# A change to a kernel

A Trainium2 kernel in raw Bass. Each change is traced through the code before it is run; then its result is given, and at the end why.

## The inputs

From the reference program:

~~~python
kernel_name = 'mk_seq_postln_d1_jaxref_r4_c45933'
_drawn_inputs = setup_inputs
def setup_inputs(seed: int=0):
    np.random.seed(seed)
    _w = jnp.asarray
    def _L0_attn_setup():
        import jax, jax.numpy as jnp
        import numpy as np
        K_FACTOR = 0.5
        key = jax.random.key(seed)
        k1, k2, k3, k4 = jax.random.split(key, 4)
        B, S, H, I = (1, 512, 1024, 2752)
        x = jax.random.normal(k1, (B, S, H), dtype=jnp.float32)
        w_gate = jax.random.normal(k2, (I, H), dtype=jnp.float32) * 0.02
        w_up = jax.random.normal(k3, (I, H), dtype=jnp.float32) * 0.02
        w_down = jax.random.normal(k4, (H, I), dtype=jnp.float32) * 0.02
        return {'x': x, 'w_gate': w_gate, 'w_up': w_up, 'w_down': w_down}
    _L0_attn_in = _L0_attn_setup()
    def _L0_ffn_setup():
        import jax, jax.numpy as jnp
        import numpy as np
        LORA_SCALING = 1.0 / 2.0
        def _qlora_linear(x, wq, A, B):
            w = jnp.tile(wq, (1, 4))
            base = x @ w.T
            lora = x @ A.T @ B.T
            return base + lora * LORA_SCALING
        key = jax.random.key(seed)
        ks = jax.random.split(key, 10)
        d, h, r = (1024, 2752, 2)
        return {'x': jax.random.normal(ks[0], (16, 1, d), dtype=jnp.float32), 'w1q': jax.random.normal(ks[1], (h, d // 4), dtype=jnp.float32) * 0.02, 'a1': jax.random.normal(ks[2], (r, d), dtype=jnp.float32) * 0.02, 'b1': jax.random.normal(ks[3], (h, r), dtype=jnp.float32) * 0.02, 'w3q': jax.random.normal(ks[4], (h, d // 4), dtype=jnp.float32) * 0.02, 'a3': jax.random.normal(ks[5], (r, d), dtype=jnp.float32) * 0.02, 'b3': jax.random.normal(ks[6], (h, r), dtype=jnp.float32) * 0.02, 'w2q': jax.random.normal(ks[7], (d, h // 4), dtype=jnp.float32) * 0.02, 'a2': jax.random.normal(ks[8], (r, h), dtype=jnp.float32) * 0.02, 'b2': jax.random.normal(ks[9], (d, r), dtype=jnp.float32) * 0.02}
    _L0_ffn_in = _L0_ffn_setup()
    _d = {'L0_attn_x': _L0_attn_in['x'], 'L0_attn_w_gate': _L0_attn_in['w_gate'], 'L0_attn_w_up': _L0_attn_in['w_up'], 'L0_attn_w_down': _L0_attn_in['w_down'], 'L0_ffn_w1q': _L0_ffn_in['w1q'], 'L0_ffn_a1': _L0_ffn_in['a1'], 'L0_ffn_b1': _L0_ffn_in['b1'], 'L0_ffn_w3q': _L0_ffn_in['w3q'], 'L0_ffn_a3': _L0_ffn_in['a3'], 'L0_ffn_b3': _L0_ffn_in['b3'], 'L0_ffn_w2q': _L0_ffn_in['w2q'], 'L0_ffn_a2': _L0_ffn_in['a2'], 'L0_ffn_b2': _L0_ffn_in['b2']}
    _x0 = _d['L0_attn_x']
    _d['L0_attn_x'] = jax.random.normal(jax.random.fold_in(jax.random.key(seed), 1), (2, 1024, 1024), dtype=_x0.dtype)
    del _x0
    return _d
def setup_inputs(seed=0):
    import zlib
    import numpy as np
    out = dict(_drawn_inputs(seed))
    spreads = {}
    factors = {'L0_ffn_a1': 8.0,
     'L0_ffn_b1': 8.0,
     'L0_ffn_a3': 8.0,
     'L0_ffn_b3': 8.0,
     'L0_ffn_a2': 8.0,
     'L0_ffn_b2': 8.0}
    for name, (base, spread) in spreads.items():
        noise = np.random.default_rng([zlib.crc32(name.encode()), seed]).standard_normal(out[name].shape)
        drawn = base * np.exp(spread * noise) if base else spread * noise
        out[name] = jnp.asarray(drawn.astype(out[name].dtype))
    for name, factor in factors.items():
        out[name] = (out[name] * factor).astype(out[name].dtype)
    return out
~~~

## The kernel

This version passes the check below. Parts that the changes do not touch are left out, as marked.

~~~python
from contextlib import ExitStack
import concourse.bass as bass
from concourse import mybir
F32 = mybir.dt.float32
F32R = mybir.dt.float32r
I8 = mybir.dt.int8
I16 = mybir.dt.int16
I32 = mybir.dt.int32
ALU = mybir.AluOpType
ACT = mybir.ActivationFunctionType
AX = mybir.AxisListType
RMAX = bass.bass_isa.ReduceOp.max
P = 128
TOK, H, I = 2048, 1024, 2752
TB = 512
NB = TOK // TB
NT = TB // P
KH = H // P
CW = 344
NJ = I // CW
KEEP_FROM = I // 2
NC = -(-I // P)
LASTC = I - (NC - 1) * P
# ... lines 24 to 32 stand in the diff
KQ = HQ // P
IQ = I // Q4
CQ = -(-IQ // P)
LASTQ = IQ - (CQ - 1) * P
R = 2
# ... lines 38 to 44 stand in the diff
    return P if c < CQ - 1 else LASTQ
class Steps:
    def __init__(self, eng, sem):
        self.eng, self.sem, self.base, self.n, self.outer = eng, sem, 0, 0, []
    def mark(self, ins):
        ins.then_inc(self.sem, 1)
        self.n += 1
        return self
    def done(self):
        self.eng.wait_ge(self.sem, self.base + self.n)
    def done_apart(self, passed):
        self.done()
        self.eng.sem_inc(passed, 1)
    def loop(self, i, per):
        self.outer.append((self.base, self.n))
        self.base, self.n = self.base + self.n + i * per, 0
    def end(self, per, count):
        assert self.n == per, (self.n, per)
        base, n = self.outer.pop()
        self.base, self.n = base, n + per * count
def program(nc, xT, xtok, wg, wu, wd, w13, w13t, w2, a13, a2, b1, b3, b2, out):
    x1 = nc.dram_tensor("x1", (NB, P, NT, H), F32, kind="Internal").ap()
    with ExitStack() as ctx:
        def sem(name):
            return ctx.enter_context(nc.semaphore(name))
# ... lines 70 to 74 left out
        at = {"next": start}
        def sb(name, shape, dt, size, offset=None):
            n = size
            for d in shape[1:]:
                n *= d
            o = at["next"] if offset is None else offset
            if offset is None:
                at["next"] = -(-(o + n) // 32) * 32
                assert at["next"] <= start + room, (name, at["next"] - start)
            at[name] = o
            return nc.alloc_sbuf_tensor_at(name, shape, dt, offset=o)
        v = sb("v", [P, NT, I], F32, 4)
        hTh = sb("hTh", [P, NC, TB], F32R, 4)
# ... lines 88 to 102 stand in the diff
        hc = sb("hc", [P, 2, NT], F32, 4)
        le = sb("le", [P, 2, NT], F32, 4)
        qa = sb("qa", [P, 2, NT], F32, 4)
        qb = sb("qb", [P, 2, NT], F32, 4)
# ... lines 107 to 113 stand in the diff
        bad = sb("bad", [P, 1], F32, 4)
        flag = sb("flag", [P, 1], F32, 4)
# ... lines 116 to 124 left out
        over = {"at": at["v"]}
# ... lines 126 to 132 left out
        w2h = put("w2h", [P, CQ, H], F32R)
# ... lines 134 to 136 left out
        a2raw = put("a2raw", [P, Q4, CQ, R], F32)
        a13s = put("a13s", [P, KH, 2 * R], F32)
        keep = put("keep", [P, 2], F32)
        t2s = put("t2s", [P, TB], F32R)
# ... lines 141 to 151 stand in the diff
        xsl = put("xsl", [P, KQ, TB], F32R)
        lg = put("lg", [P, TB], F32R)
        lu = put("lu", [P, TB], F32R)
        th = put("th", [P, TB], F32R)
# ... lines 156 to 163 left out
        over["at"] = over_bt
        braw = put("braw", [P, I + H], F32)
        over["at"] = at["wh"]
        hqh = put("hqh", [P, CQ, TB], F32R)
# ... lines 168 to 174 stand in the diff
        t_done, t_hi, t_lo = sem("t_done"), sem("t_hi"), sem("t_lo")
        d_done, d_evac = sem("d_done"), sem("d_evac")
        probe, signs = sem("probe"), sem("signs")
        bad_ready, flag_ready = sem("bad_ready"), sem("flag_ready")
        x_in, ve_ready, rstd_ready, nb_ready, norm_done, x1_out = (
            sem("x_in"), sem("ve_ready"), sem("rstd_ready"), sem("nb_ready"), sem("norm_done"), sem("x1_out"))
        xa_in = [sem(f"xa_in{i}") for i in range(2)]
        small_in, b_zero, b_in, b_ready, a_ready, keep_ready = (
            sem("small_in"), sem("b_zero"), sem("b_in"), sem("b_ready"), sem("a_ready"), sem("keep_ready"))
        l_fold = sem("l_fold")
        x1t_done, x1t_ready, t1_done, l_ready = sem("x1t_done"), sem("x1t_ready"), sem("t1_done"), sem("l_ready")
        gg_done, uu_done, s_done, h_done, f_done = (
            sem("gg_done"), sem("uu_done"), sem("s_done"), sem("h_done"), sem("f_done"))
# ... lines 188 to 250 stand in the diff
                for c0, n in ((0, CQ - 1), (CQ - 1, 1)):
                    rows = rows_of(c0)
                    sp.dma_start(a2raw[0:rows, q, c0:c0 + n, :],
                                 a2[q * IQ + c0 * P:q * IQ + c0 * P + n * rows, :].rearrange("(c p) r -> p c r", p=rows))\
                        .then_inc(small_in, 16)
            sp.wait_ge(b_zero, 1)
            for g in range(3):
                for i, (src, c0) in enumerate(((b1, 0), (b3, 0), (b2, I), (b2, I))):
                    r0 = 32 * g + R * (i % 2)
                    sp.dma_start(braw[r0:r0 + R, c0:c0 + src.shape[1]], src).then_inc(b_in, 16)
            def load_xa(b):
                sp.wait_ge(x1_out, 16 * NT * (b + 1))
# ... lines 263 to 285 stand in the diff
            load_xa(0)
            load_13(0, range(1, CQ))
            load_y(0)
            with sp.Fori(1, NB) as b:
# ... lines 290 to 293 left out
            sp.wait_ge(out_done, 16 * NT * NB)
        @block.gpsimd
        def _(pool):
# ... lines 297 to 299 left out
                                    pattern=[[-1, P]], channel_multiplier=1).then_inc(consts, 1)
            nc.gpsimd.iota(iota8[:], pattern=[[1, 8]], base=0, channel_multiplier=0,
# ... lines 302 to 323 stand in the diff
                for d in range(4):
                    one(base + ND - 4 + d, d, P if d < 2 else LASTC)
            def flagged(b):
                pool.wait_ge(bad_ready, b + 1)
                pool.sem_inc(passed_pool, 1)
                nc.gpsimd.partition_all_reduce(flag[:, 0:1], bad[:, 0:1], P, RMAX).then_inc(flag_ready, 1)
# ... lines 330 to 351 stand in the diff
            nc.gpsimd.affine_select(out=keep[:, 0:1], in_=keep[:, 0:1], compare_op=ALU.is_ge, fill=0.0, base=R - 1,
                                    pattern=[[0, 1]], channel_multiplier=-1).then_inc(keep_ready, 1)
            nc.gpsimd.affine_select(out=keep[:, 1:2], in_=keep[:, 1:2], compare_op=ALU.is_ge, fill=0.0, base=-R,
                                    pattern=[[0, 1]], channel_multiplier=1).then_inc(keep_ready, 1)
            pool.wait_ge(pe_used, USED2)
            nc.gpsimd.memset(braw[0:LR, :], 0.0).then_inc(b_zero, 1)
            for i, z in enumerate((lg, lu, t2s)):
# ... lines 359 to 365 stand in the diff
                    pool.wait_ge(hh_done, STEPS * b + m + 1)
                    nc.gpsimd.tensor_tensor(h2l[0:rows, m % 2, :], h2[0:rows, m % 2, :],
                                            h2h[0:rows, m % 2, :].bitcast(F32), ALU.subtract).then_inc(hl_done, 1)
                def low_q(c):
                    rows = rows_of(c)
                    pool.wait_ge(qh_done, CQ * b + c + 1)
                    nc.gpsimd.tensor_tensor(hql[0:rows, c, :], fold[0:rows, :], hqh[0:rows, c, :].bitcast(F32),
                                            ALU.subtract).then_inc(ql_done, 1)
# ... lines 374 to 390 left out
            steps_2(NB - 1, True)
            inv_std(2 * NB - 1)
# ... lines 393 to 443 stand in the diff
                        for h in range(2):
                            st.done()
# ... lines 446 to 465 stand in the diff
                    act.wait_ge(t_done, NC * b + c + 1)
                    if c == 0:
                        act.wait_ge(x1_out, 16 * NT * b)
                    nc.scalar.copy(hTh[0:rows, c, :], banks[c % 8][0:rows, :]).then_inc(t_hi, 1)
            def norm(b1, n, dst, sent):
                act.wait_ge(nb_ready, n + 1)
                for t in range(NT):
                    nc.scalar.activation(y[:, t, :], y[:, t, :], ACT.Identity, scale=rstd[:, t:t + 1],
                                         bias=nbias[:, t:t + 1]).then_inc(norm_done, 1)
                for t in range(NT):
# ... lines 476 to 525 stand in the diff
                    act.wait_ge(t1_done, NT * b + t)
                    act.wait_ge(l_fold, NT * b + t)
                for i in range(2):
                    nc.scalar.copy(x1T[:, 4 * i:4 * i + 4, :].rearrange("p k t -> p (k t)"), banks[5 + i][:, :])\
                        .then_inc(x1t_ready, 1)
            def steps_2(b, last):
                def high_h(m):
# ... lines 533 to 536 left out
                    nc.scalar.copy(h2h[0:rows, m % 2, :], h2[0:rows, m % 2, :]).then_inc(hh_done, 1)
                def high_q(c):
                    rows = rows_of(c)
                    act.wait_ge(f_done, CQ * b + c + 1)
                    nc.scalar.copy(hqh[0:rows, c, :], fold[0:rows, :]).then_inc(qh_done, 1)
# ... lines 542 to 563 left out
            nc.scalar.mul(b13[0:LR, :], braw[0:LR, 0:I], LORA).then_inc(b_ready, 1)
            nc.scalar.mul(b2s[0:LR, :], braw[0:LR, I:I + H], LORA).then_inc(b_ready, 1)
# ... lines 566 to 573 left out
        def _(dve):
# ... lines 575 to 583 left out
            def take_gate(b):
                with dve.Fori(0, NJ // 2) as jj:
                    st.loop(jj, 16)
                    for q in range(2):
                        for t in range(NT):
                            dve.wait_ge(g_freed, 8 + 4 * NJ * b + 8 * jj + 4 * q + t + 1)
# ... lines 590 to 599 left out
            def count(b, r):
# ... lines 601 to 605 left out
                dve.wait_ge(signs, ROUNDS * b + r + 1)
# ... lines 607 to 612 left out
            def search(b):
# ... lines 614 to 620 left out
                for r in range(ROUNDS):
# ... lines 622 to 638 left out
                    step(V.tensor_tensor(qa[:, 0, :], qa[:, 0, :], qb[:, 1, :], ALU.mult))
# ... lines 640 to 648 stand in the diff
                        st.done_apart(passed_dve)
                        step(V.max(out=cand[:, 8 * c:8 * c + 8], in_=scr[:]))
                    st.done_apart(passed_dve)
                    step(V.max(out=top8[:], in_=cand[:]))
# ... lines 653 to 663 left out
                dve.sem_inc(passed_dve, 1)
# ... lines 665 to 667 left out
                with dve.Else():
                    dve.sem_inc(exact_s, EXACT)
# ... lines 670 to 760 left out
            def turned(b):
                for c in range(NC):
                    rows = P if c < NC - 1 else LASTC
                    dve.wait_ge(t_hi, NC * b + c + 1)
                    V.tensor_tensor(hTl[0:rows, c, :], banks[c % 8][0:rows, :], hTh[0:rows, c, :].bitcast(F32),
                                    ALU.subtract).then_inc(t_lo, 1)
# ... lines 767 to 775 left out
            with dve.Fori(1, NB) as b:
# ... lines 777 to 780 left out
                used = used_base(b, False)
# ... lines 782 to 820 left out
            def steps_2(b):
                for m in range(STEPS):
# ... lines 823 to 836 left out
                    elif q > 1:
                        st.done()
                        ins = V.tensor_tensor(fold[0:rows, :], fold[0:rows, :], h2[0:rows, m % 2, :], ALU.add)
                        if q == 3:
                            ins.then_inc(f_done, 1)
                            dve.wait_ge(f_done, CQ * b + c + 1)
# ... lines 843 to 864 left out
            V.scalar_tensor_tensor(out=b13[64:LR, :], in0=braw[64:LR, 0:I], scalar=LORA,
                                   in1=b13[64:LR, :].bitcast(F32), op0=ALU.mult, op1=ALU.subtract).then_inc(b_ready, 1)
            V.scalar_tensor_tensor(out=b2s[64:LR, :], in0=braw[64:LR, I:I + H], scalar=LORA,
                                   in1=b2s[64:LR, :].bitcast(F32), op0=ALU.mult, op1=ALU.subtract).then_inc(b_ready, 1)
# ... lines 869 to 888 left out
        def _(pe):
            pe.wait_ge(consts, 2)
            def three(dst, ah, al, bh, bl, start, stop):
# ... lines 892 to 902 stand in the diff
                                    if k == 0:
                                        pe.wait_ge(freed, 4 * NJ * b + 8 * jj + 4 * q + t + 1)
                                    tt = slice(t * P, (t + 1) * P)
                                    ins = three(banks[4 * q + t][:, 0:CW], xTh[:, k, tt], xTl[:, k, tt], wh[:, w],
                                                wl[:, w], k == 0, k == KH - 1)
                                    if k == KH - 1 and t < NT - 1:
                                        ins.then_inc(done, 1)
                            ins.then_inc(pe_used, 1)
            def down(b1, base):
                for c in range(NC):
                    rows = P if c < NC - 1 else LASTC
                    for n in range(2):
                        d = 2 * c + n
                        pe.wait_ge(lo_done, base + d + 1)
                        w = slice((d % 4) * 512, (d % 4 + 1) * 512)
                        for t in range(NT):
                            tt = slice(t * P, (t + 1) * P)
                            ins = three(banks[2 * t + n][:, :], hTh[0:rows, c, tt], hTl[0:rows, c, tt],
                                        wh[0:rows, w], wl[0:rows, w], c == 0, c == NC - 1)
                            if c == NC - 1 and t < NT - 1:
                                ins.then_inc(d_done, 1)
                        ins.then_inc(pe_used, 1)
            def turn(b):
                pe.wait_ge(u_freed, 8 + 4 * NJ * (b + 1))
                for c in range(NC):
                    rows = P if c < NC - 1 else LASTC
                    if c >= 8:
                        pe.wait_ge(t_lo, NC * b + c - 8 + 1)
                        pe.sem_inc(passed_pe, 1)
                    for t in range(NT):
# ... lines 933 to 956 stand in the diff
                    pe.wait_ge(x1t_ready, 2 * (NT * b + t))
                for k in range(KH):
# ... lines 959 to 961 left out
            def low_rank(b, t):
                pe.wait_ge(x1t_ready, 2 * (NT * b + t + 1))
                if t == 0:
                    pe.sem_inc(passed_pe, 1)
                for k in range(KH):
                    ins = nc.tensor.matmul(banks[7][0:2 * R, t * P:(t + 1) * P], a13s[:, k, :], x1T[:, k, :],
# ... lines 968 to 974 stand in the diff
                    rows = rows_of(c)
                    pe.wait_ge(hl_done, STEPS * b + m + 1)
                    pe.sem_inc(passed_pe, 1)
                    w = a2s[0:rows, q, c, :]
                    i1 = nc.tensor.matmul(banks[4][0:2 * R, :], w, h2h[0:rows, m % 2, :], start=m == 0, stop=False)
                    if frees:
                        i1.then_inc(pe_used, 4)
                    nc.tensor.matmul(banks[4][0:2 * R, :], w, h2l[0:rows, m % 2, :], start=False,
                                     stop=m == STEPS - 1).then_inc(t2_done, 1)
                for m in range(STEPS):
                    c, q = m // Q4, m % Q4
                    rows = rows_of(c)
                    if q == 0:
                        pe.wait_ge(lo_done, base + 4 * c + 4)
                        pe.sem_inc(passed_pe, 1)
                    for i, (low_x, done) in enumerate(((lg, gg_done), (lu, uu_done))):
                        dst = banks[2 * (m % 2) + i][0:rows, :]
                        if m >= 2:
                            pe.wait_ge((s_done, h_done)[i], STEPS * b + m - 1)
                            pe.sem_inc(passed_pe, 1)
# ... lines 995 to 998 left out
                        nc.tensor.matmul(dst, b13[0:LR, mm], low_x[0:LR, :], start=False, stop=True).then_inc(done, 1)
# ... lines 1000 to 1003 left out
            def down_2(b, t):
                if t == 0:
                    pe.wait_ge(ql_done, CQ * (b + 1))
                    pe.sem_inc(passed_pe, 1)
                elif t >= 2:
                    pe.wait_ge(e_evac, 2 * NT * b + 2 * (t - 1))
                    pe.sem_inc(passed_pe, 1)
                tt = slice(t * P, (t + 1) * P)
                for n in range(2):
                    dst, w = banks[2 * (t % 2) + n][:, :], slice(n * 512, (n + 1) * 512)
# ... lines 1014 to 1017 left out
                    if t == 0 and n == 0:
                        pe.wait_ge(t2_ready, b + 1)
                        pe.sem_inc(passed_pe, 1)
                    nc.tensor.matmul(dst, t2s[0:LR, tt], b2s[0:LR, w], start=False, stop=True).then_inc(e_done, 1)
# ... lines 1022 to 1024 left out
                turn_x(0, t)
                low_rank(0, t)
# ... lines 1027 to 1033 stand in the diff
                    turn_x(b + 1, t)
                    down_2(b, t)
# ... lines 1036 to 1039 left out
def kernel(L0_attn_x, L0_attn_w_gate, L0_attn_w_up, L0_attn_w_down, L0_ffn_w1q, L0_ffn_a1, L0_ffn_b1, L0_ffn_w3q,
# ... lines 1041 to 1045 left out
    xT = np.ascontiguousarray(x.reshape(NB, TB, KH, P).transpose(0, 3, 2, 1)).reshape(NB, P, KH * TB)
# ... lines 1047 to 1052 left out
    w13 = np.ascontiguousarray(full.transpose(2, 0, 4, 5, 1, 3)).reshape(CQ - 1, 2, KQ, P, Q4 * P)
    w13t = np.ascontiguousarray(w[:, :, (CQ - 1) * P:].transpose(0, 3, 4, 1, 2)).reshape(2, KQ, P, Q4 * LASTQ)
    a13 = np.concatenate([np.asarray(L0_ffn_a1), np.asarray(L0_ffn_a3)]).reshape(2 * R, KH, P)
    def turned(a):
        return np.ascontiguousarray(np.asarray(a).T)
# ... lines 1058 to 1067 left out
~~~

## The check

Each version is built for the chip and then run in the instruction-level simulator with its race detector on. The run must end, and the outputs must be finite and agree with the reference within bounds. A version can fail by a data race, a semaphore race, a deadlock, NaN or inf, wrong values, a read of memory that it has not written, or a refusal by the build. The simulator fills memory that was never written with NaN and refuses most reads of bytes that still belong to an earlier tile.

## Change 1, to the kernel above

~~~diff
--- before.py
+++ after.py
@@ -24,9 +24,7 @@
 ROUNDS = 6
 BIG = 1.0e30
 EPS = 1e-5
-NX, NG, ND, NU = KH, NJ * KH // 2, 2 * NC, NJ * KH // 2
-RAW0 = NX + NG + NU
-RAWB = NX + NG + ND + NU
+NG, ND, NU = NJ * KH // 2, 2 * NC, NJ * KH // 2
 USED0, USEDB = NG + NU, NG + ND + NU
 Q4 = 4
 HQ = H // Q4
@@ -38,7 +36,6 @@
 LORA = 0.5
 STEPS = CQ * Q4
 LR = 96
-RAW2 = RAW0 + RAWB * (NB - 1) + ND
 NW2, NW13 = 2 * CQ, 4 * CQ
 USED2 = USED0 + USEDB * (NB - 1) + ND
 def rows_of(c):
@@ -88,15 +85,16 @@
         hTl = sb("hTl", [P, NC, TB], F32R, 4)
         xTh = sb("xTh", [P, KH, TB], F32R, 4)
         xTl = sb("xTl", [P, KH, TB], F32R, 4)
-        raw = sb("raw", [P, 2, 2 * CW], F32, 4)
         wh = sb("wh", [P, 8 * CW], F32R, 4)
         wl = sb("wl", [P, 8 * CW], F32R, 4)
+        x_in_place = sb("x_in_place", [P, KH, TB], F32, 4, offset=at["xTl"])
+        w_in_place = sb("w_in_place", [P, 8 * CW], F32, 4, offset=at["wl"])
         sgn = sb("sgn", [P, NT, I], I8, 1)
         junkd = sb("junkd", [P, I], I8, 1)
         junka = sb("junka", [P, I // 2], I8, 1)
         ident = sb("ident", [P, P], F32, 4)
         y = sb("y", [P, NT, H], F32, 4, offset=at["hTh"])
-        scr = sb("scr", [P, I // 4], F32, 4, offset=at["junkd"])
+        scr = sb("scr", [P, I // 2], F32, 4)
         mags = sb("mags", [P, NT, NJ], F32, 4)
         tc = sb("tc", [P, 2, NT], F32, 4)
         lc = sb("lc", [P, 2, NT], F32, 4)
@@ -107,7 +105,7 @@
         negt = sb("negt", [P, NT], F32, 4)
         ssum = sb("ssum", [P, 2, 2], F32, 4)
         sadd = sb("sadd", [P, 2], F32, 4)
-        cand = sb("cand", [P, 32], F32, 4)
+        cand = sb("cand", [P, 16], F32, 4)
         top8 = sb("top8", [P, 8], F32, 4)
         pick = sb("pick", [P, 8], F32, 4)
         iota8 = sb("iota8", [P, 8], F32, 4)
@@ -141,11 +139,13 @@
         assert over["at"] <= at["hTh"]
         over["at"] = at["xTh"]
         w2l = put("w2l", [P, CQ, H], F32R)
+        w2_in_place = sb("w2_in_place", [P, CQ, H], F32, 4, offset=at["w2l"])
         xa = put("xa", [P, 2, H], F32)
-        assert over["at"] <= at["raw"]
+        assert over["at"] <= at["wh"]
         over["at"] = at["hTh"] + NT * H * 4
         w13h = put("w13h", [P, 8, 512], F32R)
         w13l = put("w13l", [P, 8, 512], F32R)
+        w13_in_place = sb("w13_in_place", [P, 8, 512], F32, 4, offset=at["w13l"])
         x1T = put("x1T", [P, KH, P], F32)
         xf = put("xf", [P, KQ, P], F32)
         xsh = put("xsh", [P, KQ, TB], F32R)
@@ -168,7 +168,11 @@
         hql = put("hql", [P, CQ, TB], F32R)
         assert over["at"] <= at["junkd"]
         banks = [bank(f"bank{i}") for i in range(8)]
-        raw_in = [sem(f"raw_in{i}") for i in range(2)]
+        raw_in = [sem(f"raw_in{i}") for i in range(4)]
+        x_raw = [sem(f"x_raw{i}") for i in range(KH)]
+        x_hi, x_lo = sem("x_hi"), sem("x_lo")
+        w2_raw = [sem(f"w2_raw{i}") for i in range(NW2)]
+        w2_hi, w2_lo = sem("w2_hi"), sem("w2_lo")
         hi_done, lo_done, pe_used = sem("hi_done"), sem("lo_done"), sem("pe_used")
         g_done, g_freed = sem("g_done"), sem("g_freed")
         u_done, u_freed = sem("u_done"), sem("u_freed")
@@ -188,63 +192,88 @@
         hh_done, hl_done, t2_done, t2_ready = sem("hh_done"), sem("hl_done"), sem("t2_done"), sem("t2_ready")
         qh_done, ql_done, e_done, e_evac, y_in, out_done = (
             sem("qh_done"), sem("ql_done"), sem("e_done"), sem("e_evac"), sem("y_in"), sem("out_done"))
-        passed_dve, passed_pool, passed_pe = sem("passed_dve"), sem("passed_pool"), sem("passed_pe")
+        passed_dve, passed_pool, passed_pe, passed_sp = (
+            sem("passed_dve"), sem("passed_pool"), sem("passed_pe"), sem("passed_sp"))
         exact_s = sem("exact_s")
         consts, dve_s, act_s, pool_s = sem("consts"), sem("dve_s"), sem("act_s"), sem("pool_s")
         block = ctx.enter_context(nc.Block())
-        def raw_base(b, first):
-            return 0 if first else RAW0 + RAWB * (b - 1)
         def used_base(b, first):
             return 0 if first else USED0 + USEDB * (b - 1)
+        def landed(base, i):
+            return 4 * base + 16 * (i // 4) + 16
         def free_g(i, b, first):
             return (used_base(b, first) + i - 4 + 1) if (i >= 4 or not first) else None
         def free_d(i, base):
-            return base - 4 + min(i, 2) + 1 if i < 4 else base + i - 4 + 1
+            return base + i - 4 + 1
         def free_u(i, base, first):
             if first or i >= 4:
                 return base + i - 4 + 1
             return base - 4 + min(i + 1, 3) + 1
         @block.sync
         def _(sp):
-            def load(n, slot, src, width):
-                if n is not None:
-                    sp.wait_ge(lo_done, n - 1)
-                sp.dma_start(raw[0:src.shape[0], slot, 0:width], src).then_inc(raw_in[slot], 16)
-            def load_x(b, base, first):
-                for k in range(NX):
-                    load(None if first and k < 2 else base + k, k % 2, xT[bass.ds(b, 1), :, k * TB:(k + 1) * TB]
-                         .rearrange("o p n -> (o p) n"), TB)
+            def load(slot, dst, src, free):
+                if free is not None:
+                    sp.wait_ge(pe_used, free)
+                sp.sem_inc(passed_sp, 1)
+                sp.dma_start(dst, src).then_inc(raw_in[slot], 16)
+            def load_gu_piece(w, chunk, i, free):
+                c, s = i % 4 * 2 * CW, slice(i % 4 * 2 * CW, (i % 4 + 1) * 2 * CW)
+                load(i % 4, w_in_place[:, s],
+                     w[bass.ds(chunk, 1), :, c:c + 2 * CW].rearrange("o p n -> (o p) n"), free)
+            def load_head(b, base, first):
+                for i in range(4):
+                    for k in (2 * i, 2 * i + 1):
+                        if not first:
+                            sp.wait_ge(pe_used, base - 4 + i + 1)
+                        sp.sem_inc(passed_sp, 1)
+                        sp.dma_start(x_in_place[:, k, :], xT[bass.ds(b, 1), :, k * TB:(k + 1) * TB]
+                                     .rearrange("o p n -> (o p) n")).then_inc(x_raw[k], 16)
+                    load_gu_piece(wg, 0, i, None if first else base - 4 + i + 1)
             def load_gu(w, base):
-                with sp.Fori(0, NJ // 2) as jj:
-                    for i in range(8):
-                        c = (i % 4) * 2 * CW
-                        load(base + 8 * jj + i, i % 2,
-                             w[bass.ds(2 * jj + i // 4, 1), :, c:c + 2 * CW].rearrange("o p n -> (o p) n"), 2 * CW)
-            def load_d(base):
-                with sp.Fori(0, NC - 1) as c:
-                    for n in range(2):
-                        load(base + 2 * c + n, n, wd[bass.ds(c * P, P), n * 512:(n + 1) * 512], 512)
-                for n in range(2):
-                    load(base + 2 * (NC - 1) + n, n, wd[(NC - 1) * P:I, n * 512:(n + 1) * 512], 512)
+                with sp.Fori(0, NJ // 2 - 1) as jj:
+                    for i in range(4, 12):
+                        load_gu_piece(w, 2 * jj + i // 4, i, base + 8 * jj + i - 3)
+                for i in range(NG - 4, NG):
+                    load_gu_piece(w, NJ - 1, i, base + i - 3)
+            def load_u(base, first):
+                for i in range(4):
+                    load_gu_piece(wu, 0, i, free_u(i, base, first))
+                load_gu(wu, base)
+            def load_d(base, between=None):
+                def piece(c, d, free, rows=P):
+                    s = slice(d % 4 * 512, (d % 4 + 1) * 512)
+                    load(d % 4, w_in_place[0:rows, s], wd[bass.ds(c * P, rows), d % 2 * 512:(d % 2 + 1) * 512], free)
+                for d in range(4):
+                    piece(d // 2, d, free_d(d, base))
+                if between is not None:
+                    between()
+                with sp.Fori(1, ND // 4 - 1) as g:
+                    for d in range(4):
+                        piece(2 * g + d // 2, d, base + 4 * g + d - 3)
+                for d in range(ND - 4, ND):
+                    piece(d // 2, d, base + d - 3, P if d < ND - 2 else LASTC)
             def x_tiles(b1, used):
                 sp.wait_ge(pe_used, used)
+                sp.sem_inc(passed_sp, 1)
                 sp.dma_start(y[:, :, :], xtok[bass.ds(b1, 1), :, :, :].rearrange("o p t h -> (o p) t h"))\
                     .then_inc(x_in, 16)
-            load_x(0, 0, True)
-            load_gu(wg, NX)
-            load_gu(wu, NX + NG)
+            load_head(0, 0, True)
+            load_gu(wg, 0)
+            load_u(NG, True)
             with sp.Fori(1, NB) as b:
-                base = raw_base(b, False)
-                load_x(b, base, False)
-                load_gu(wg, base + NX)
-                load_d(base + NX + NG)
-                x_tiles(b - 1, used_base(b, False) + NG + 16)
-                load_gu(wu, base + NX + NG + ND)
-            load_d(raw_base(NB, False))
+                base = used_base(b, False)
+                load_head(b, base, False)
+                load_gu(wg, base)
+                load_d(base + NG)
+                x_tiles(b - 1, base + NG + 16)
+                load_u(base + NG + ND, False)
+            def load_w2():
+                for d in range(NW2):
+                    rows = rows_of(d // 2)
+                    sp.dma_start(w2_in_place[0:rows, d // 2, (d % 2) * 512:(d % 2 + 1) * 512],
+                                 w2[d // 2 * P:d // 2 * P + rows, (d % 2) * 512:(d % 2 + 1) * 512]).then_inc(w2_raw[d], 16)
+            load_d(used_base(NB, False), load_w2)
             x_tiles(NB - 1, used_base(NB, False) + 16)
-            for d in range(NW2):
-                rows = rows_of(d // 2)
-                load(RAW2 + d, d % 2, w2[d // 2 * P:d // 2 * P + rows, (d % 2) * 512:(d % 2 + 1) * 512], 512)
             sp.wait_ge(t_done, NC * NB)
             sp.dma_start(a13s[:, :, :], a13).then_inc(small_in, 16)
             for q in range(Q4):
@@ -263,23 +292,33 @@
                 for t in range(NT):
                     if t >= 2 or not (isinstance(b, int) and b == 0):
                         sp.wait_ge(x1t_done, NT * b + t - 1)
+                    sp.sem_inc(passed_sp, 1)
                     sp.dma_start(xa[:, t % 2, :], x1[bass.ds(b, 1), :, t, :].rearrange("o p h -> (o p) h"))\
                         .then_inc(xa_in[t % 2], 16)
             def load_13(b, chunks):
-                base = RAW2 + NW2 + NW13 * b
+                base = USED2 + NW13 * b
                 for c in chunks:
+                    first = isinstance(b, int) and b == 0
                     for i in range(4):
                         w, k = i // 2, i % 2
-                        if c < CQ - 1:
-                            load(base + 4 * c + i, i % 2, w13[c, w, k], 512)
+                        s, m = (c % 2) * 4 + i, Q4 * rows_of(c)
+                        if first and c < 2:
+                            sp.wait_ge(pe_used, USED2)
                         else:
-                            load(base + 4 * c + i, i % 2, w13t[w, k], Q4 * LASTQ)
+                            sp.wait_ge(pe_used, base + 4 * (c - 1))
+                        if not (first and c == 0):
+                            sp.sem_inc(passed_sp, 1)
+                            sp.wait_ge(hi_done, base + 4 * (c - 1) + i + 1)
+                        sp.sem_inc(passed_sp, 1)
+                        sp.dma_start(w13_in_place[:, s, 0:m], w13[c, w, k] if c < CQ - 1 else w13t[w, k])\
+                            .then_inc(raw_in[i], 16)
             def load_y(b):
                 sp.wait_ge(x1_out, 16 * NT * NB)
                 if isinstance(b, int) and b == 0:
                     pass
                 else:
                     sp.wait_ge(out_done, 16 * NT * b)
+                sp.sem_inc(passed_sp, 1)
                 sp.dma_start(y[:, :, :], x1[bass.ds(b, 1), :, :, :].rearrange("o p t h -> (o p) t h"))\
                     .then_inc(y_in, 16)
             load_13(0, (0,))
@@ -302,22 +341,30 @@
                            allow_small_or_imprecise_dtypes=True).then_inc(consts, 1)
             nc.gpsimd.memset(mhalf[:], -0.5).then_inc(pool_s, 1)
             pool.wait_ge(pool_s, 2)
-            def low(n, slot, hi, lo, width, rows=P):
+            def less(hi, lo, landed, done):
+                nc.gpsimd.tensor_tensor(lo, landed, hi.bitcast(F32), ALU.subtract).then_inc(done, 1)
+            def low(n, hi, lo, landed):
                 pool.wait_ge(hi_done, n + 1)
-                nc.gpsimd.tensor_tensor(lo, raw[0:rows, slot, 0:width], hi.bitcast(F32), ALU.subtract)\
-                    .then_inc(lo_done, 1)
-            def low_x(base):
-                for k in range(NX):
-                    low(base + k, k % 2, xTh[:, k, :], xTl[:, k, :], TB)
-            def low_gu(base):
-                with pool.Fori(0, NJ // 2) as jj:
+                less(hi, lo, landed, lo_done)
+            def low_gu_piece(n, i):
+                s = slice((i % 4) * 2 * CW, (i % 4 + 1) * 2 * CW)
+                low(n, wh[:, s], wl[:, s], w_in_place[:, s])
+            def low_head(b, base):
+                for i in range(4):
+                    for k in (2 * i, 2 * i + 1):
+                        pool.wait_ge(x_hi, KH * b + k + 1)
+                        less(xTh[:, k, :], xTl[:, k, :], x_in_place[:, k, :], x_lo)
+                    low_gu_piece(base + i, i)
+            def low_gu(base, given=0):
+                for i in range(given, 8):
+                    low_gu_piece(base + i, i)
+                with pool.Fori(1, NJ // 2) as jj:
                     for i in range(8):
-                        s = slice((i % 4) * 2 * CW, (i % 4 + 1) * 2 * CW)
-                        low(base + 8 * jj + i, i % 2, wh[:, s], wl[:, s], 2 * CW)
+                        low_gu_piece(base + 8 * jj + i, i)
             def low_d(base):
                 def one(n, d, rows):
                     s = slice((d % 4) * 512, (d % 4 + 1) * 512)
-                    low(n, d % 2, wh[0:rows, s], wl[0:rows, s], 512, rows)
+                    low(n, wh[0:rows, s], wl[0:rows, s], w_in_place[0:rows, s])
                 with pool.Fori(0, NC // 2 - 1) as c:
                     for d in range(4):
                         one(base + 4 * c + d, d, P)
@@ -330,22 +377,27 @@
             def inv_std(b1):
                 pool.wait_ge(ve_ready, b1 + 1)
                 nc.gpsimd.tensor_tensor(rstd[:], ve[:], mhalf[:], ALU.pow).then_inc(rstd_ready, 1)
-            low_x(0)
-            low_gu(NX)
+            low_head(0, 0)
+            low_gu(0, 4)
+            for i in range(8):
+                low_gu_piece(NG + i, i)
             flagged(0)
-            low_gu(NX + NG)
+            with pool.Fori(1, NJ // 2) as jj:
+                for i in range(8):
+                    low_gu_piece(NG + 8 * jj + i, i)
             with pool.Fori(1, NB) as b:
-                base = raw_base(b, False)
-                low_x(base)
-                low_gu(base + NX)
-                low_d(base + NX + NG)
+                base = used_base(b, False)
+                low_head(b, base)
+                low_gu(base, 4)
+                low_d(base + NG)
                 flagged(b)
                 inv_std(b - 1)
-                low_gu(base + NX + NG + ND)
-            low_d(raw_base(NB, False))
+                low_gu(base + NG + ND)
+            low_d(used_base(NB, False))
             for d in range(NW2):
                 c, s, rows = d // 2, slice((d % 2) * 512, (d % 2 + 1) * 512), rows_of(d // 2)
-                low(RAW2 + d, d % 2, w2h[0:rows, c, s], w2l[0:rows, c, s], 512, rows)
+                pool.wait_ge(w2_hi, d + 1)
+                less(w2h[0:rows, c, s], w2l[0:rows, c, s], w2_in_place[0:rows, c, s], w2_lo)
             inv_std(NB - 1)
             nc.gpsimd.memset(keep[:], 1.0).then_inc(pool_s, 1)
             pool.wait_ge(pool_s, 3)
@@ -359,7 +411,7 @@
                 nc.gpsimd.memset(z[0:LR, :].bitcast(F32), 0.0).then_inc(keep_ready, 1)
             def low_13(b, c, i):
                 s, m = (c % 2) * 4 + i, Q4 * rows_of(c)
-                low(RAW2 + NW2 + NW13 * b + 4 * c + i, i % 2, w13h[:, s, 0:m], w13l[:, s, 0:m], m)
+                low(USED2 + NW13 * b + 4 * c + i, w13h[:, s, 0:m], w13l[:, s, 0:m], w13_in_place[:, s, 0:m])
             def steps_2(b, last):
                 def low_h(m):
                     rows = rows_of(m // Q4)
@@ -393,51 +445,43 @@
         @block.scalar
         def _(act):
             st = Steps(act, act_s)
-            def high(n, slot, hi, width, free, rows=P):
-                act.wait_ge(raw_in[slot], n[0])
-                if free is not None:
-                    act.wait_ge(pe_used, free)
-                nc.scalar.copy(hi, raw[0:rows, slot, 0:width]).then_inc(hi_done, 1)
-            def landed(base, i):
-                return [base * 8 + 16 * (i // 2) + 16]
-            def high_x(base, b, first):
-                for k in range(NX):
-                    free = None if first else used_base(b, False) - 4 + k // 2 + 1
-                    high(landed(base, k), k % 2, xTh[:, k, :], TB, free)
-            def high_gu(base, jbase, i, free):
+            def high(count, slot, hi, piece):
+                act.wait_ge(raw_in[slot], count)
+                nc.scalar.copy(hi, piece).then_inc(hi_done, 1)
+            def high_gu_piece(count, i):
                 s = slice((i % 4) * 2 * CW, (i % 4 + 1) * 2 * CW)
-                high(landed(base, i + jbase * 0), i % 2, wh[:, s], 2 * CW, free)
-            def high_d(base, d, used, rows=P):
+                high(count, i % 4, wh[:, s], w_in_place[:, s])
+            def high_d(base, d):
+                rows = P if d < ND - 2 else LASTC
                 s = slice((d % 4) * 512, (d % 4 + 1) * 512)
-                high(landed(base, d), d % 2, wh[0:(P if d < ND - 2 else LASTC), s], 512, free_d(d, used),
-                     P if d < ND - 2 else LASTC)
-            def evac(b, j, p, ubase):
+                high(landed(base, d), d % 4, wh[0:rows, s], w_in_place[0:rows, s])
+            def head(b, base):
+                for i in range(4):
+                    for k in (2 * i, 2 * i + 1):
+                        act.wait_ge(x_raw[k], 16 * b + 16)
+                        nc.scalar.copy(xTh[:, k, :], x_in_place[:, k, :]).then_inc(x_hi, 1)
+                    high_gu_piece(landed(base, i), i)
+            def evac(b, j, p, base):
                 for t in range(NT):
                     if t < NT - 1:
                         act.wait_ge(g_done, 3 * NJ * b + 3 * j + t + 1)
                     else:
-                        act.wait_ge(pe_used, ubase + 4 * j + 4)
+                        act.wait_ge(pe_used, base + 4 * j + 4)
                     nc.scalar.activation(v[:, t, bass.ds(j * CW, CW)], banks[4 * p + t][:, 0:CW], ACT.Silu)\
                         .then_inc(g_freed, 1)
-            def gate(b, base, ubase, first):
-                for i in range(4):
-                    high(landed(base, i), i % 2, wh[:, i * 2 * CW:(i + 1) * 2 * CW], 2 * CW,
-                         None if first else ubase - 4 + i + 1)
+            def gate(b, base, first):
                 if not first:
                     act.wait_ge(t_done, NC * b)
                 def ahead(jj, q):
-                    for i in range(4):
-                        n = 4 * (q + 1) + i
-                        high([base * 8 + 64 * jj + 16 * (n // 2) + 16], i % 2,
-                             wh[:, i * 2 * CW:(i + 1) * 2 * CW], 2 * CW, ubase + 8 * jj + n - 4 + 1)
+                    for i in range(4 * q + 4, 4 * q + 8):
+                        high_gu_piece(landed(base + 8 * jj, i), i)
                 with act.Fori(0, NJ // 2 - 1) as jj:
                     for q in range(2):
                         ahead(jj, q)
-                        evac(b, 2 * jj + q, q, ubase)
+                        evac(b, 2 * jj + q, q, base)
                 ahead(NJ // 2 - 1, 0)
-                evac(b, NJ - 2, 0, ubase)
-                return lambda: evac(b, NJ - 1, 1, ubase)
-            def search(b, pieces):
+                evac(b, NJ - 2, 0, base)
+            def search(b, piece):
                 for r in range(ROUNDS):
                     act.wait_ge(probe, ROUNDS * b + r + 1)
                     for t in (2, 3):
@@ -446,20 +490,17 @@
                             ins = nc.scalar.activation(junka[:, :], v[:, t, h * (I // 2):(h + 1) * (I // 2)], ACT.Sign,
                                                        bias=negt[:, t:t + 1], accum_out=ssum[:, t - 2, h:h + 1])
                             st.mark(ins)
+                            if t == 2 or h == 0:
+                                piece()
                     st.done()
                     act.sem_inc(signs, 1)
-                    pieces(r)
-            def up(base, ubase, first, lead):
-                for i in range(4):
-                    if i >= lead:
-                        high(landed(base, i), i % 2, wh[:, i * 2 * CW:(i + 1) * 2 * CW], 2 * CW,
-                             free_u(i, ubase, first))
-                for i in range(4, 8):
-                    high(landed(base, i), i % 2, wh[:, (i - 4) * 2 * CW:(i - 3) * 2 * CW], 2 * CW, ubase + i - 3)
+                    piece()
+            def up(base, given):
+                for i in range(given, 8):
+                    high_gu_piece(landed(base, i), i)
                 with act.Fori(1, NJ // 2) as jj:
                     for i in range(8):
-                        high([base * 8 + 64 * jj + 16 * (i // 2) + 16], i % 2,
-                             wh[:, (i % 4) * 2 * CW:(i % 4 + 1) * 2 * CW], 2 * CW, ubase + 8 * jj + i - 3)
+                        high_gu_piece(landed(base + 8 * jj, i), i)
             def turned(b):
                 for c in range(NC):
                     rows = P if c < NC - 1 else LASTC
@@ -476,50 +517,47 @@
                     act.wait_ge(norm_done, NT * n + t + 1)
                     act.dma_start(dst[bass.ds(b1, 1), :, t, :].rearrange("o p h -> (o p) h"), y[:, t, :])\
                         .then_inc(sent, 16)
-            high_x(0, 0, True)
-            tail = gate(0, NX, 0, True)
-            tail()
-            search(0, lambda r: None)
-            up(NX + NG, NG, True, 0)
+            head(0, 0)
+            gate(0, 0, True)
+            for i in range(4):
+                high_gu_piece(landed(NG, i), i)
+            evac(0, NJ - 1, 1, 0)
+            ahead_u = list(range(4, 8))
+            search(0, lambda: ahead_u and high_gu_piece(landed(NG, ahead_u[0]), ahead_u.pop(0)))
+            up(NG, 8)
+            def block_1(b, last):
+                base = used_base(b, False)
+                gate(b, base, False)
+                for d in range(4):
+                    high_d(base + NG, d)
+                evac(b, NJ - 1, 1, base)
+                ahead_d = list(range(4, ND))
+                search(b, lambda: high_d(base + NG, ahead_d.pop(0)))
+                for d in ahead_d:
+                    high_d(base + NG, d)
+                up(base + NG + ND, 0)
+                norm(b - 1, b - 1, x1, x1_out)
+                if not last:
+                    head(b + 1, base + USEDB)
+                turned(b)
+            head(1, USED0)
             turned(0)
-            with act.Fori(1, NB) as b:
-                base, used = raw_base(b, False), used_base(b, False)
+            with act.Fori(1, NB - 1) as b:
                 st.loop(b - 1, 4 * ROUNDS)
-                high_x(base, b, False)
-                tail = gate(b, base + NX, used, False)
-                dbase = base + NX + NG
-                for d in range(4):
-                    high_d(dbase, d, used + NG)
-                tail()
-                given = [4]
-                def pieces(r):
-                    for _ in range(5):
-                        high_d(dbase, given[0], used + NG)
-                        given[0] += 1
-                search(b, pieces)
-                while given[0] < ND:
-                    high_d(dbase, given[0], used + NG)
-                    given[0] += 1
-                up(base + NX + NG + ND, used + NG + ND, False, 0)
-                norm(b - 1, b - 1, x1, x1_out)
-                turned(b)
-                st.end(4 * ROUNDS, NB - 1)
+                block_1(b, False)
+                st.end(4 * ROUNDS, NB - 2)
+            block_1(NB - 1, True)
             for d in range(ND):
-                high_d(raw_base(NB, False), d, used_base(NB, False))
+                high_d(used_base(NB, False), d)
+            act.wait_ge(t_done, NC * NB)
             for d in range(NW2):
                 c, s, rows = d // 2, slice((d % 2) * 512, (d % 2 + 1) * 512), rows_of(d // 2)
-                if d == 0:
-                    act.wait_ge(t_done, NC * NB)
-                high([RAW2 * 8 + 16 * (d // 2) + 16], d % 2, w2h[0:rows, c, s], 512, None, rows)
+                act.wait_ge(w2_raw[d], 16)
+                nc.scalar.copy(w2h[0:rows, c, s], w2_in_place[0:rows, c, s]).then_inc(w2_hi, 1)
             norm(NB - 1, NB - 1, x1, x1_out)
             def high_13(b, c, i):
                 s, m = (c % 2) * 4 + i, Q4 * rows_of(c)
-                n = NW2 + NW13 * b + 4 * c + i
-                if isinstance(b, int) and b == 0 and c < 2:
-                    free = USED2
-                else:
-                    free = USED2 + NW13 * b + 4 * (c - 1)
-                high([RAW2 * 8 + (NW2 + NW13 * b + 4 * c) * 8 + 16 * (i // 2) + 16], i % 2, w13h[:, s, 0:m], m, free)
+                high(4 * (USED2 + NW13 * b) + 16 * (c + 1), i, w13h[:, s, 0:m], w13_in_place[:, s, 0:m])
             def turned_x(b, t):
                 act.wait_ge(x1t_done, NT * b + t + 1)
                 if not (isinstance(b, int) and b == 0 and t == 0):
@@ -640,9 +678,9 @@
                     st.done()
                     step(V.tensor_tensor(tc[:, 0, :], qa[:, 0, :], lc[:, 0, :], ALU.add))
                 step(V.tensor_scalar(qa[:, 0, :], hc[:, 1, :], -(KEEP_FROM + 1.0), None, ALU.add))
-                Q = I // 4
+                Q = I // 2
                 for t in range(NT):
-                    for c in range(4):
+                    for c in range(2):
                         st.done()
                         step(V.scalar_tensor_tensor(out=scr[:], in0=v[:, t, c * Q:(c + 1) * Q], scalar=hc[:, 0, t:t + 1],
                                                     in1=v[:, t, c * Q:(c + 1) * Q], op0=ALU.is_lt, op1=ALU.mult))
@@ -892,11 +930,18 @@
                 nc.tensor.matmul(dst, ah, bh, start=start, stop=False)
                 nc.tensor.matmul(dst, ah, bl, start=False, stop=False)
                 return nc.tensor.matmul(dst, al, bh, start=False, stop=stop)
-            def gate_up(b, base, xwait, done, freed):
-                with pe.Fori(0, NJ // 2) as jj:
-                    for q in range(2):
+            def gate_up(b, base, done, freed, takes_x=False):
+                chunks(b, base, 0, (0,), done, freed, takes_x)
+                chunks(b, base, 0, (1,), done, freed)
+                with pe.Fori(1, NJ // 2) as jj:
+                    chunks(b, base, jj, (0, 1), done, freed)
+            def chunks(b, base, jj, qs, done, freed, takes_x=False):
+                if True:
+                    for q in qs:
                         for i in range(4):
                             pe.wait_ge(lo_done, base + 8 * jj + 4 * q + i + 1)
+                            if takes_x:
+                                pe.wait_ge(x_lo, KH * b + 2 * i + 2)
                             for k in (2 * i, 2 * i + 1):
                                 w = slice(k * CW, (k + 1) * CW)
                                 for t in range(NT):
@@ -933,24 +978,24 @@
                         ins = nc.tensor.transpose(banks[c % 8][0:rows, t * P:(t + 1) * P],
                                                   v[:, t, c * P:c * P + rows], ident[:, :])
                     ins.then_inc(t_done, 1)
-            gate_up(0, NX, None, g_done, g_freed)
+            gate_up(0, 0, g_done, g_freed, True)
             pe.wait_ge(g_freed, 8 + 4 * NJ)
-            gate_up(0, NX + NG, None, u_done, u_freed)
+            gate_up(0, NG, u_done, u_freed)
             turn(0)
             with pe.Fori(1, NB) as b:
-                base = raw_base(b, False)
+                base = used_base(b, False)
                 pe.wait_ge(t_lo, NC * b)
                 pe.sem_inc(passed_pe, 1)
-                gate_up(b, base + NX, None, g_done, g_freed)
+                gate_up(b, base, g_done, g_freed, True)
                 pe.wait_ge(g_freed, 8 + 4 * NJ * (b + 1))
                 pe.sem_inc(passed_pe, 1)
-                down(b - 1, base + NX + NG)
+                down(b - 1, base + NG)
                 pe.wait_ge(d_evac, 8 * b)
                 pe.sem_inc(passed_pe, 1)
-                gate_up(b, base + NX + NG + ND, None, u_done, u_freed)
+                gate_up(b, base + NG + ND, u_done, u_freed)
                 turn(b)
             pe.wait_ge(t_lo, NC * NB)
-            down(NB - 1, raw_base(NB, False))
+            down(NB - 1, used_base(NB, False))
             def turn_x(b, t):
                 pe.wait_ge(xa_in[t % 2], 16 * (2 * b + t // 2 + 1))
                 if not (isinstance(b, int) and b == 0 and t == 0):
@@ -968,7 +1013,7 @@
                                            start=k == 0, stop=k == KH - 1)
                 ins.then_inc(t1_done, 1)
             def steps_2(b):
-                base = RAW2 + NW2 + NW13 * b
+                base = USED2 + NW13 * b
                 pe.wait_ge(l_ready, b + 1)
                 def low_h(m, frees):
                     c, q = m // Q4, m % Q4
@@ -1027,7 +1072,7 @@
             pe.wait_ge(b_ready, 4)
             pe.wait_ge(a_ready, 2 * Q4)
             pe.wait_ge(keep_ready, 5)
-            pe.wait_ge(lo_done, RAW2 + NW2)
+            pe.wait_ge(w2_lo, NW2)
             with pe.Fori(0, NB - 1) as b:
                 steps_2(b)
                 for t in range(NT):
~~~

### Trace

1. Hunks in order.
 - Constants: NX, RAW0, RAWB and RAW2 go.
 - SBUF: `raw` goes. `x_in_place` lies on xTl, `w_in_place` on wl, `w2_in_place` on w2l, `w13_in_place` on w13l. `scr` gets its own I//2 floats; `cand` is 16 wide.
 - Semaphores: raw_in grows to 4; x_raw, x_hi, x_lo, w2_raw, w2_hi, w2_lo and passed_sp are new.
 - SP: every load waits on pe_used; `load_head` interleaves x and gate pieces; w2 loads sit inside the last `load_d`; `load_13` waits on pe_used and hi_done.
 - Pool: in-place subtracts, eight up pieces before `flagged(0)`.
 - ACT: `head(b+1)` before `turned(b)`, pieces inside `search`, loop over b=1,2 plus a last copy.
 - DVE: two halves in the search. PE: `chunks` with x_lo waits, new bases.

2. Constants: NJ=8, NG=NU=32, NC=22, ND=44, USED0=64, USEDB=108, NB=4, CQ=6, NW2=12, NW13=24. USED2 = 64+324+44 = 432. hi_done, lo_done and pe_used now count the same main pieces, 432 before the w13 stage, so `base = USED2 + NW13 * b` fits all three.

3. Space: `raw` held 2·688·4 = 5504 B. `scr` now takes 1376·4 = 5504 B, and `cand` falls by 64 B; all are multiples of 32. The total does not grow. wh, wl and sgn keep their distances to junkd, so the wh overlay assert sees the same gap. w2l (24576 B) plus xa (8192 B) ends exactly at xTh+32768 = wh, which `assert over["at"] <= at["wh"]` allows.

4. One piece's path: DMA writes `w_in_place`, ACT copies to wh after `raw_in[slot]`, Pool waits `hi_done, n + 1` and writes wl over its own input, PE waits lo_done. Input and output have the same partitions, order and 4-byte elements, so each core reads and writes only its own share of an element. Both inputs are SBUF, legal for GpSimd. PE reads wl only after Pool's increment.

5. Is the DMA over wl ordered after PE? Gate piece n=8jj+i waits pe_used ≥ base+8jj+i-3, the end of piece n-4. Trip jj=0, i=4 waits base+1; jj=2, i=11 waits base+24 for piece 27; i=28..31 waits base+25..28. Chunks are 1..6, then 7. ACT lost its pe_used wait for wh, but its raw_in wait follows a DMA issued after that wait.

6. Geometry changes. Down pieces are 512 wide on gate pieces of 688: d=1 spans gate pieces 0,1 and needs base-2; d=2 and d=3 need base-1. `free_d` gives base-3, -2, -1, base: enough, and d=3 also protects raw_in[3]. Up pieces over down pieces: i=0 spans d 0,1 and gets base-2; i=1 spans d 1,2 and gets base-1; i=2,3 get base. All covered.

7. raw_in counts: `landed` = 4·base + 16·(i//4)+16. All bases (64, 96, 140, 172, ...) are multiples of 4, so each slot has base/4 earlier loads. Up piece 7 of block 0: 128+16+16=160, the tenth load of slot 3. Could a later load fill the wait? A load on a slot follows the pe_used of its predecessor, so only one is in flight. This matters because a shared semaphore under two DMAs may pass early, as the Trainium skill states in "DMA: Bandwidth & Descriptors". For w13 chunk 1 the pe_used wait alone would not protect the slot; `sp.wait_ge(hi_done, base + 4 * (c - 1) + i + 1)` closes it.

8. Down loads: d=0..3, g=1..9 covers 4..39, then 40..43, rows 128 up to 41 and 64 for 42,43: 2688+64=2752. In bounds; Pool and ACT use the same rows.

9. x: k=2i and 2i+1 for the next block wait base-4+i+1, the last up chunk's piece i, which read exactly these k. x_raw[k] reaches 16b+16. PE checks x_lo ≥ 8b+2i+2 in chunk 0 only; by its last piece all eight are in. Later chunks follow on the same PE queue.

10. w2 loads follow the wait pe_used ≥ 388, the end of the last up pass, so xTh and xTl are free. w2h lies in v and is written after `act.wait_ge(t_done, NC * NB)`. Pool waits w2_hi, PE waits w2_lo 12. xa, on xTl's upper half, comes after x1_out.

11. w13 buffers: w13l spans hTh+32768..49152, last read by the final down; chunks 0,1 wait USED2=432. Chunk 2 waits 436, chunk 5 waits 448; block 1 chunk 0 waits base-4, chunk 4 of block 0. CQ is even, so slot parity holds. high_13 expects 4·432+16(c+1): chunk 0 is the 109th load of its slot, 1744. Agrees.

12. Deadlock in block 0? ACT in search wants up pieces 4..7; SP wants pe_used 33..36; PE wants lo_done 33..36, done by Pool before `flagged(0)`. PE chunk 0 needs only the initial u_freed credits. No cycle. Main block: search issues 4·6=24 of 40 down pieces, the other 16 follow it; Pool's flagged comes after all 44 and DVE needs only signs during the rounds. Closes.

13. `head(b+1)` before `turned(b)`: its loads depend on the end of up(b), not on t_hi. PE turns afterwards and gate b+1 waits t_lo. Pool's low_head comes after its up pieces. The last copy has no head, matching SP and Pool. Steps: 24 marks per block, `st.end(4 * ROUNDS, NB - 2)` for two trips, then block 3 adds onto that.

14. w13 stage: SP now holds at pe_used where ACT held. Chunk 5 of block 0 needs chunk 3 used in steps_2(0), whose x part came in through load_xa(0) earlier. The Fori body and ACT's tail order are left out; the visible dependencies form no cycle.

15. DVE's `search`: halves 0..1375 and 1376..2751, eight maxima each, then eight of 16: still the row's top eight. Each pass keeps `st.done_apart`. The step count falls by 16, while `dve.sem_inc(exact_s, EXACT)` uses an EXACT whose definition is left out. Is it derived from the steps? It cannot be settled from the printed lines and remains a risk.

16. Weighing: no printed line gives a race, bad count or cycle. The riskiest access is the DMA of raw weights over wl, closed by `sp.wait_ge(pe_used, free)`; the slot reuse in load_13 is closed by its hi_done wait. The unseen EXACT is the main doubt. The forecast is a pass.

Verdict before the run: it passes the check (chance of passing: 79 in 100).

### Result

The version passed the check.

## Why change 1 passed

A near version failed with a semaphore race:

~~~text
SemaphoreRace: SP (I-555) increments semaphore 103:raw_in3 from 384 to 400 and is not ordered after Activation (I-2461)'s wait for it >= 384, which can be met by SP (I-537) (incremented it to 384) and also by this update: on hardware the wait may pass after either.
~~~

From that version to this one:

~~~diff
--- before.py
+++ after.py
@@ -205,5 +205,5 @@
             return (used_base(b, first) + i - 4 + 1) if (i >= 4 or not first) else None
         def free_d(i, base):
-            return base - 4 + min(i, 2) + 1 if i < 4 else base + i - 4 + 1
+            return base + i - 4 + 1
         def free_u(i, base, first):
             if first or i >= 4:
@@ -215,5 +215,5 @@
                 if free is not None:
                     sp.wait_ge(pe_used, free)
-                    sp.sem_inc(passed_sp, 1)
+                sp.sem_inc(passed_sp, 1)
                 sp.dma_start(dst, src).then_inc(raw_in[slot], 16)
             def load_gu_piece(w, chunk, i, free):
@@ -226,5 +226,5 @@
                         if not first:
                             sp.wait_ge(pe_used, base - 4 + i + 1)
-                            sp.sem_inc(passed_sp, 1)
+                        sp.sem_inc(passed_sp, 1)
                         sp.dma_start(x_in_place[:, k, :], xT[bass.ds(b, 1), :, k * TB:(k + 1) * TB]
                                      .rearrange("o p n -> (o p) n")).then_inc(x_raw[k], 16)
@@ -255,4 +255,5 @@
             def x_tiles(b1, used):
                 sp.wait_ge(pe_used, used)
+                sp.sem_inc(passed_sp, 1)
                 sp.dma_start(y[:, :, :], xtok[bass.ds(b1, 1), :, :, :].rearrange("o p t h -> (o p) t h"))\
                     .then_inc(x_in, 16)
@@ -292,4 +293,5 @@
                     if t >= 2 or not (isinstance(b, int) and b == 0):
                         sp.wait_ge(x1t_done, NT * b + t - 1)
+                    sp.sem_inc(passed_sp, 1)
                     sp.dma_start(xa[:, t % 2, :], x1[bass.ds(b, 1), :, t, :].rearrange("o p h -> (o p) h"))\
                         .then_inc(xa_in[t % 2], 16)
@@ -306,5 +308,7 @@
                             sp.wait_ge(pe_used, base + 4 * (c - 1))
                         if not (first and c == 0):
+                            sp.sem_inc(passed_sp, 1)
                             sp.wait_ge(hi_done, base + 4 * (c - 1) + i + 1)
+                        sp.sem_inc(passed_sp, 1)
                         sp.dma_start(w13_in_place[:, s, 0:m], w13[c, w, k] if c < CQ - 1 else w13t[w, k])\
                             .then_inc(raw_in[i], 16)
@@ -315,4 +319,5 @@
                 else:
                     sp.wait_ge(out_done, 16 * NT * b)
+                sp.sem_inc(passed_sp, 1)
                 sp.dma_start(y[:, :, :], x1[bass.ds(b, 1), :, :, :].rearrange("o p t h -> (o p) t h"))\
                     .then_inc(y_in, 16)
~~~

The tightest place is the hand-over from gate pieces to down pieces. Slot 3 of `raw_in` counts one load per four pieces, so down piece d=3 must not be issued until gate piece `base-1` is known to have landed or has been waited for. `return base + i - 4 + 1` makes SP wait for `pe_used >= base` there. PE reaches that count only after Pool's and ACT's work on that piece.

The near version had `base - 4 + min(i, 2) + 1`, which is `base-1` for d=3. In block 1, `used_base` is 64 and the down base is 96. ACT's wait for 384 is piece 95, the 24th load of slot 3. The load raising 384 to 400 is piece 99, let through at 95 instead of 96. That mapping to pieces is computed; the message prints only the counts. For the wl bytes 95 was enough, since d=3 lies inside gate piece 2's columns, so the semaphore alone was at fault there.

The old formula also stands in the kernel before change 1, which passes. There ACT used it to guard wh, and `sp.wait_ge(lo_done, n - 1)` guarded the loads.

The same line holds back `load_w2` until 388. At 387 the last up piece could still be reading xTh under w2l (not run).

The rule comes from the message; the Trainium skill's "DMA: Bandwidth & Descriptors" gives the chip hazard of two DMAs in flight on one semaphore.

The trace in hindsight. The forecast was right. Step 6 decided it, noting that `free_d` gives base for d=3 and that this "also protects raw_in[3]"; step 7 gave the reason, one load in flight per slot.

Step 7 is false where it says "A load on a slot follows the pe_used of its predecessor" and excepts only "w13 chunk 1". For w13 chunk c the wait is `base + 4 * (c - 1)`, which covers chunk c-2, while the slot's predecessor is chunk c-1. Chunk 2 of block 0 waits 436, but chunk 1 ends at 440. The `hi_done` wait orders chunks 2 to 5 as well, and chunk 0 of later blocks. Step 1 is too broad where it says that every load waits on pe_used: the first x pieces and the first four gate pieces of block 0 have no such wait, and they need none. The w2 loads have none of their own either and rest on the wait for d=3 before them.

Steps 14 and 15 rested on left-out lines, the ACT tail and EXACT. In the simulator the pass clears both on the path that ran; the printed lines do not show whether the exact search was taken. It says nothing about the chip.

To carry over. When a load's guard is moved from one progress counter to another, check for each slot at every phase boundary that the threshold, or another wait before the load, covers the previous load on that slot's semaphore, not only the bytes overwritten.
